# A change to a kernel

A Trainium2 kernel in Tile for eight cores. Each change is traced through the code before it is run; then its result is given, and at the end why.

## The inputs

From the reference program:

~~~python
kernel_name = 'mk_seq_preln_d1_jaxref_r4_37a244'
_drawn_inputs = setup_float32
def setup_float32(seed: int=0):
    np.random.seed(seed)
    _w = jnp.asarray
    def _L0_attn_setup():
        import jax, jax.numpy as jnp
        import numpy as np
        EPS = 1e-06
        def _feature_map(x):
            return jax.nn.elu(x) + 1.0
        key = jax.random.key(0)
        ks = jax.random.split(key, 4)
        B, L, C = (4, 2048, 256)
        s = 1.0 / np.sqrt(C)
        x = jax.random.normal(ks[0], (B, L, C), dtype=jnp.float32)
        Wq = jax.random.normal(ks[1], (C, C), dtype=jnp.float32) * s
        Wk = jax.random.normal(ks[2], (C, C), dtype=jnp.float32) * s
        Wv = jax.random.normal(ks[3], (C, C), dtype=jnp.float32) * s
        bq = jnp.zeros((C,), jnp.float32)
        bk = jnp.zeros((C,), jnp.float32)
        bv = jnp.zeros((C,), jnp.float32)
        return {'x': x, 'Wq': Wq, 'bq': bq, 'Wk': Wk, 'bk': bk, 'Wv': Wv, 'bv': bv}
    _L0_attn_in = _L0_attn_setup()
    def _L0_ffn_setup():
        import jax, jax.numpy as jnp
        import numpy as np
        D_MODEL = 256
        NUM_EXPERTS = 8
        HIDDEN = 1024
        TOP_K = 2
        key = jax.random.key(0)
        ks = jax.random.split(key, 6)
        x = jax.random.normal(ks[0], (2, 256, D_MODEL), dtype=jnp.float32)
        gate_w = jax.random.normal(ks[1], (NUM_EXPERTS, D_MODEL), dtype=jnp.float32) * (1.0 / np.sqrt(D_MODEL))
        w1 = jax.random.normal(ks[2], (NUM_EXPERTS, HIDDEN, D_MODEL), dtype=jnp.float32) * (1.0 / np.sqrt(D_MODEL))
        b1 = jax.random.normal(ks[3], (NUM_EXPERTS, HIDDEN), dtype=jnp.float32) * 0.01
        w2 = jax.random.normal(ks[4], (NUM_EXPERTS, D_MODEL, HIDDEN), dtype=jnp.float32) * (1.0 / np.sqrt(HIDDEN))
        b2 = jax.random.normal(ks[5], (NUM_EXPERTS, D_MODEL), dtype=jnp.float32) * 0.01
        return {'x': x, 'gate_w': gate_w, 'w1': w1, 'b1': b1, 'w2': w2, 'b2': b2}
    _L0_ffn_in = _L0_ffn_setup()
    _d = {'L0_attn_x': _L0_attn_in['x'], 'L0_attn_Wq': _L0_attn_in['Wq'], 'L0_attn_bq': _L0_attn_in['bq'], 'L0_attn_Wk': _L0_attn_in['Wk'], 'L0_attn_bk': _L0_attn_in['bk'], 'L0_attn_Wv': _L0_attn_in['Wv'], 'L0_attn_bv': _L0_attn_in['bv'], 'L0_ffn_gate_w': _L0_ffn_in['gate_w'], 'L0_ffn_w1': _L0_ffn_in['w1'], 'L0_ffn_b1': _L0_ffn_in['b1'], 'L0_ffn_w2': _L0_ffn_in['w2'], 'L0_ffn_b2': _L0_ffn_in['b2']}
    _x0 = _d['L0_attn_x']
    _d['L0_attn_x'] = jax.random.normal(jax.random.fold_in(jax.random.key(0), 1), (1, 4096, 256), dtype=_x0.dtype)
    del _x0
    return _d
def setup_float32(seed=0):
    import zlib
    import numpy as np
    out = dict(_drawn_inputs(seed))
    spreads = {'L0_attn_bq': (0.0, 0.8), 'L0_attn_bk': (0.0, 0.8), 'L0_attn_bv': (0.0, 0.1)}
    factors = {'L0_attn_Wq': 2.801, 'L0_ffn_b1': 8.0, 'L0_ffn_b2': 8.0}
    for name, (base, spread) in spreads.items():
        noise = np.random.default_rng([zlib.crc32(name.encode()), seed]).standard_normal(out[name].shape)
        drawn = base * np.exp(spread * noise) if base else spread * noise
        out[name] = jnp.asarray(drawn.astype(out[name].dtype))
    for name, factor in factors.items():
        out[name] = (out[name] * factor).astype(out[name].dtype)
    return out
def setup_inputs():
    return {k: jnp.asarray(v).astype(jnp.bfloat16) for k, v in setup_float32(0).items()}
~~~

## The kernel

This version passes the check below.

~~~python
import ml_dtypes
import numpy as np
from concourse import mybir
import concourse.bass as bass
from concourse.libnrt import PhysicalAddress, get_dma_mask_from_physical, logical_to_physical_core_id
BF = mybir.dt.bfloat16
F16 = mybir.dt.float16
F32 = mybir.dt.float32
I32 = mybir.dt.int32
U32 = mybir.dt.uint32
ACT = mybir.ActivationFunctionType
ALU = mybir.AluOpType
ET = mybir.EngineType
AX = mybir.AxisListType
G8 = [list(range(8))]
NE = 8
def input_shard_spec():
    c = ("core_a", "core_b", "hbm")
    return {
        "L0_attn_x": (None, c, None),
        "L0_ffn_w1": (c, None, None),
        "L0_ffn_b1": (c, None),
        "L0_ffn_w2": (c, None, None),
    }
def kernel(tc, ins, outs):
    nc = tc.nc
    x = ins["L0_attn_x"]
    out = outs[0]
    with (
        tc.sbuf_pool(name="cst", bufs=1) as cp,
        tc.sbuf_pool(name="ovl", bufs=1) as op,
        tc.psum_pool(name="gen", bufs=6) as gp,
        tc.psum_pool(name="acc", bufs=1) as qp,
    ):
        def bank(dt=F32):
            t = gp.tile([128, 512 if dt == F32 else 1024], dt, name="bank", tag="bank")
            return t
        top = [0]
        def early(name, shape, dt):
            n = 4 if dt == F32 else 2
            for d in shape[1:]:
                n *= d
            t = op.tile(shape, dt, name=name, offset=top[0])
            top[0] += (n + 31) // 32 * 32
            assert top[0] <= 32768
            return t
        RB = 65536
        RC = RB + 16384
        manual = tc.manual_schedule()
        manual.__enter__()
        xs = early("xs", [128, 4, 256], BF)
        wkv = early("wkv", [128, 2, 512], BF)
        w1s = op.tile([128, 8, 256], BF, name="w1s", offset=RB)
        wq = early("wq", [128, 2, 256], BF)
        rows = cp.tile([32, 128], BF, name="rows")
        b1r = early("b1r", [128, 1024], BF)
        w2s = op.tile([128, 2, 1024], BF, name="w2s", offset=RB + 4096)
        bkv = cp.tile([128, 512], BF, name="bkv")
        bqr = cp.tile([128, 256], BF, name="bqr")
        two = cp.tile([128, 128], BF, name="two")
        ones = cp.tile([128, 128], BF, name="ones")
        nc.vector.memset(ones[:], 1.0)
        nc.vector.memset(bkv[:], 0.0)
        nc.vector.memset(bkv[0:2, 0:256], 1.0)
        nc.vector.memset(b1r[:].bitcast(F32), 0.0)
        nc.gpsimd.memset(bqr[:], 0.0)
        nc.gpsimd.memset(bqr[0:2, :], 1.0)
        nc.vector.memset(two[:], 0.0)
        nc.vector.memset(two[0:2, :], 1.0)
        xv = x[0].rearrange("(p i) d -> p i d", p=128)
        w1v = ins["L0_ffn_w1"][0].rearrange("(n p) d -> p n d", p=128)
        for i in range(4):
            (nc.scalar if i == 3 else nc.sync).dma_start(out=xs[:, i, :], in_=xv[:, i, :])
        nc.scalar.preload_act_table_set("natural_log_exp_and_others")
        nc.scalar.dma_start(out=bkv[0:1, 0:256], in_=ins["L0_attn_bk"][:].unsqueeze(0))
        nc.scalar.dma_start(out=bkv[0:1, 256:512], in_=ins["L0_attn_bv"][:].unsqueeze(0))
        nc.sync.dma_start(out=wkv[:, :, 0:256], in_=ins["L0_attn_Wk"].rearrange("(k p) c -> p k c", p=128))
        nc.sync.dma_start(out=wkv[:, :, 256:512], in_=ins["L0_attn_Wv"].rearrange("(k p) c -> p k c", p=128))
        nc.sync.dma_start(out=w1s[:, 0:1, :], in_=w1v[:, 0:1, :])
        nc.sync.dma_start(out=b1r[0:1, :], in_=ins["L0_ffn_b1"][:, :])
        nc.sync.dma_start(out=w2s[:], in_=ins["L0_ffn_w2"][0].rearrange("(m p) h -> p m h", p=128))
        nc.sync.dma_start(out=wq[:], in_=ins["L0_attn_Wq"].rearrange("(k p) c -> p k c", p=128))
        nc.sync.dma_start(out=bqr[0:1, :], in_=ins["L0_attn_bq"][:].unsqueeze(0))
        nc.sync.dma_start(out=w1s[:, 1:8, :], in_=w1v[:, 1:8, :])
        nc.sync.dma_start(out=rows[16:32, :], in_=ins["L0_ffn_gate_w"].rearrange("e (j p) -> (e j) p", p=128))
        nc.sync.dma_start(out=rows[0:16, :], in_=ins["L0_ffn_b2"].rearrange("e (j p) -> (e j) p", p=128))
        one = ones[:]
        eps = cp.tile([128, 1], F32, name="eps")
        nc.vector.memset(eps[:], 1e-5)
        neg1 = cp.tile([128, 1], F32, name="neg1")
        nc.vector.memset(neg1[:], -1.0)
        dif = cp.tile([128, 128], F32, name="dif")
        nc.gpsimd.iota(dif[:], [[1, 128]], base=0, channel_multiplier=-1, allow_small_or_imprecise_dtypes=True)
        ident = cp.tile([128, 128], BF, name="ident")
        nc.vector.tensor_scalar(out=ident[:], in0=dif[:], scalar1=0.0, scalar2=None, op0=ALU.is_equal)
        nident = early("nident", [128, 128], BF)
        nc.vector.tensor_scalar(out=nident[:], in0=ident[:], scalar1=-1.0, scalar2=None, op0=ALU.mult)
        last = early("last", [128, 128], BF)
        nc.vector.memset(last[:], 0.0)
        nc.vector.memset(last[0:1, 127:128], 1.0)
        xn2 = [cp.tile([128, 256], BF, name=f"xn2_{i}") for i in range(4)]
        vaug = early("vaug", [128, 4, 8, 33], BF)
        epr = cp.tile([128, 8], BF, name="epr")
        hi = float(np.asarray(1e-6 / 128, dtype=ml_dtypes.bfloat16))
        nc.gpsimd.memset(epr[0:64, :], hi)
        nc.gpsimd.memset(epr[64:128, :], (1e-6 - 64 * hi) / 64)
        hdif = cp.tile([128, 4], F32, name="hdif")
        nc.gpsimd.iota(hdif[:], [[-32, 4]], base=0, channel_multiplier=1, allow_small_or_imprecise_dtypes=True)
        iota8 = cp.tile([128, 8], F32, name="iota8")
        nc.gpsimd.iota(iota8[:], [[1, 8]], base=0, channel_multiplier=0, allow_small_or_imprecise_dtypes=True)
        iota1 = cp.tile([128, 512], F16, name="iota1")
        nc.gpsimd.iota(iota1[:], [[1, 512]], base=1, channel_multiplier=0, allow_small_or_imprecise_dtypes=True)
        sid = cp.tile([128, 8], F32, name="sid")
        nc.gpsimd.iota(sid[:], [[128, 8]], base=0, channel_multiplier=1, allow_small_or_imprecise_dtypes=True)
        pm = [op.tile([128, 4, 512], BF, name=f"pm{e}", offset=32768 + 4096 * e) for e in range(NE)]
        def clear(*es):
            for e in es:
                nc.gpsimd.memset(pm[e][:].rearrange("p i c -> p (i c)").bitcast(F32), 0.0)
        clear(0, 1, 2, 3)
        pmx = cp.tile([128, 4, 1536], BF, name="pmx")
        cum = cp.tile([128, 9], F32, name="cum")
        nc.gpsimd.memset(cum[:, 0:1], 0.0)
        zer = cp.tile([128, 8], F32, name="zer")
        wte = cp.tile([128, 4, 10], BF, name="wte")
        nc.gpsimd.iota(wte[:, :, 8], [[0, 4]], base=1, channel_multiplier=1, allow_small_or_imprecise_dtypes=True)
        nc.gpsimd.iota(wte[:, :, 9], [[128, 4]], base=0, channel_multiplier=0, allow_small_or_imprecise_dtypes=True)
        nc.gpsimd.memset(zer[:], 0.0)
        for i in range(4):
            nc.gpsimd.memset(xn2[i][:, 255:256], 1.0)
        ypsum = [qp.tile([128, 512], F32, name=f"ypsum{m}") for m in range(2)]
        wide = ones[:].unsqueeze(1).to_broadcast([128, 4, 128])
        for u in range(7):
            nc.tensor.matmul(ypsum[u % 2][:].rearrange("p (a c) -> p a c", a=4), lhsT=one, rhs=wide, start=True, stop=True)
        def rstd(out, tmp, var):
            nc.scalar.activation(out=tmp, in_=var, func=ACT.Ln, bias=eps[:])
            nc.scalar.activation(out=out, in_=tmp, func=ACT.Exp, scale=-0.5)
        st = cp.tile([128, 4, 6], F32, name="st")
        mv = cp.tile([128, 4, 2], F32, name="mv")
        lnv = cp.tile([128, 4], F32, name="lnv")
        rs = cp.tile([128, 4], F32, name="rs")
        xn = early("xn", [128, 4, 256], BF)
        xnt = early("xnt", [128, 2, 512], BF)
        tbs = [bank(BF) for _ in range(2)]
        kps = [bank() for _ in range(2)]
        vps = [bank() for _ in range(2)]
        sqx = cp.tile([128, 256], F32, name="sqx")
        sx = cp.tile([128, 2], F32, name="sx")
        mx2 = cp.tile([128, 1], F32, name="mx2")
        for c, f in enumerate((ACT.Copy, ACT.Square)):
            nc.scalar.activation(out=sqx[:], in_=xs[:, 3, :], func=f, accum_out=sx[:, c:c + 1])
        for i in range(2):
            nc.vector.bn_stats(out=st[:, i, :], in_=xs[:, i, :])
        for i in range(2):
            nc.vector.bn_aggr(out=mv[:, i, :], in_=st[:, i, :])
        nc.vector.scalar_tensor_tensor(out=mx2[:], in0=sx[:, 0:1], scalar=1.0 / 65536.0, in1=sx[:, 0:1], op0=ALU.mult, op1=ALU.mult)
        nc.vector.bn_stats(out=st[:, 2, :], in_=xs[:, 2, :])
        nc.vector.scalar_tensor_tensor(out=mv[:, 3, 1:2], in0=sx[:, 1:2], scalar=1.0 / 256.0, in1=mx2[:], op0=ALU.mult, op1=ALU.subtract)
        nc.vector.bn_aggr(out=mv[:, 2, :], in_=st[:, 2, :])
        nc.vector.tensor_scalar(out=mv[:, 3, 0:1], in0=sx[:, 0:1], scalar1=1.0 / 256.0, scalar2=None, op0=ALU.mult)
        pieces = [(0, 1), (1, 2), (2, 4), (4, 6), (6, 8)]
        w1o = [op.tile([128, 2, hi - lo, 128], BF, name=f"w1o{lo}", offset=RB + 8192 + 512 * lo) for lo, hi in pieces]
        w2o = op.tile([128, 2048], BF, name="w2o", offset=RB + 12288)
        rstd(rs[:, 0:2], lnv[:, 0:2], mv[:, 0:2, 1])
        def bias(ts, b, c):
            nc.tensor.matmul(ts[b][:].rearrange("p (i c) -> p i c", i=2), lhsT=two[:], rhs=bkv[:, c:c + 256].unsqueeze(1).to_broadcast([128, 2, 256]), start=True, stop=False, skip_group_check=True)
        def project(ts, b, c):
            for u in range(2):
                for k in range(2):
                    nc.tensor.matmul(ts[b][:, u * 256:(u + 1) * 256], lhsT=xnt[:, k, b * 256 + u * 128:b * 256 + (u + 1) * 128], rhs=wkv[:, k, c:c + 256], start=False, stop=(k == 1), skip_group_check=True)
        def fold(ps, lo, n):
            v = ps.rearrange("p (k j t) -> p k j t", k=2, j=n)
            for j in range(n):
                nc.tensor.matmul(v[:, :, j, :], lhsT=w1s[:, lo + j, 255:256].to_broadcast([128, 128]), rhs=nident[:].unsqueeze(1).to_broadcast([128, 2, 128]), start=True, stop=False, skip_group_check=True)
                for k in range(2):
                    nc.tensor.matmul(v[:, k, j, :], lhsT=w1s[:, lo + j, k * 128:(k + 1) * 128], rhs=ident[:], start=False, stop=(k == 0), skip_group_check=True)
                nc.tensor.matmul(v[:, 1, j, :], lhsT=last[:], rhs=b1r[:, (lo + j) * 128:(lo + j + 1) * 128], start=False, stop=True, skip_group_check=True)
        def turn_xn(b):
            for u in range(2):
                for k in range(2):
                    nc.tensor.transpose(tbs[b][:, k * 256 + u * 128:k * 256 + u * 128 + 128], xn[:, 2 * b + u, k * 128:(k + 1) * 128], ident[:])
        bias(kps, 0, 0)
        bias(kps, 1, 0)
        rstd(rs[:, 2:4], lnv[:, 2:4], mv[:, 2:4, 1])
        ex = [early(f"ex{b}", [128, 512], BF) for b in range(2)]
        kf = early("kf", [128, 4, 256], BF)
        for i in range(4):
            nc.vector.tensor_scalar(out=xn[:, i, :], in0=xs[:, i, :], scalar1=mv[:, i, 0:1], scalar2=rs[:, i:i + 1], op0=ALU.subtract, op1=ALU.mult)
        for k in range(2):
            nc.tensor.transpose(tbs[0][:, k * 128:(k + 1) * 128], xn[:, 0, k * 128:(k + 1) * 128], ident[:])
        for k in range(2):
            nc.tensor.matmul(ypsum[1][:, k * 128:(k + 1) * 128], lhsT=xn[:, 1, k * 128:(k + 1) * 128], rhs=ident[:], start=True, stop=True)
        bias(vps, 0, 256)
        turn_xn(1)
        for u, src in enumerate((tbs[0], ypsum[1])):
            nc.scalar.activation(out=xnt[:, :, u * 128:(u + 1) * 128], in_=src[:, 0:256].rearrange("p (k t) -> p k t", k=2), func=ACT.Copy)
        nc.vector.tensor_copy(out=xnt[:, :, 256:512], in_=tbs[1][:, 0:512].rearrange("p (k t) -> p k t", k=2))
        project(kps, 0, 0)
        bias(vps, 1, 256)
        project(kps, 1, 0)
        upper = cp.tile([128, 128], BF, name="upper")
        nc.vector.tensor_scalar(out=upper[:], in0=dif[:], scalar1=0.0, scalar2=None, op0=ALU.is_gt)
        nc.vector.memset(vaug[:, :, :, 32:33], 1.0)
        hge = cp.tile([128, 4], F32, name="hge")
        nc.vector.tensor_scalar(out=hge[:], in0=hdif[:], scalar1=0.0, scalar2=None, op0=ALU.is_ge)
        hmask = cp.tile([128, 4], F32, name="hmask")
        nc.vector.scalar_tensor_tensor(out=hmask[:], in0=hdif[:], scalar=32.0, in1=hge[:], op0=ALU.is_lt, op1=ALU.mult)
        kvg = early("kvg", [128, 8, 66], F32)
        w1g = [cp.tile([128, 8, 256 * (hi - lo)], BF, name=f"w1g{lo}") for lo, hi in pieces]
        w2g = [cp.tile([128, 8, 512], BF, name=f"w2g{b}") for b in range(4)]
        coll = tc.collective(replica_groups=G8, shared_outs=[kvg[:], *[w[:] for w in w1g + w2g]], sems=10)
        cc = coll.__enter__()
        incs = {}
        def send(n, dst, src):
            incs[n] = (cc.sems[n], cc.remote_dma_broadcast_einops(dst, src, remote_sem=cc.sems[n], repeat="R p f -> S p R f"), dst)
        def recv(n):
            sem, inc, dst = incs[n]
            cc.wait_inc(sem, inc, acquire=[dst])
        fold(ypsum[0][:, 0:256], 0, 1)
        for b in range(2):
            project(vps, b, 256)
        for b in range(2):
            nc.scalar.activation(out=ex[b][:], in_=kps[b][:], func=ACT.Exp, bias=neg1[:])
            nc.vector.scalar_tensor_tensor(out=kf[:, 2 * b:2 * b + 2, :].rearrange("p i c -> p (i c)"), in0=ex[b][:], scalar=1.0, in1=kps[b][:], op0=ALU.min, op1=ALU.max)
            if b == 0:
                nc.vector.tensor_copy(out=w1o[0][:].rearrange("p k j t -> p (k j t)"), in_=ypsum[0][:, 0:256])
        send(1, w1g[0][:], w1o[0][:].rearrange("p k j t -> p (k j t)"))
        clear(4, 5)
        for b in range(2):
            nc.scalar.activation(out=vaug[:, 2 * b:2 * b + 2, :, 0:32], in_=vps[b][:].rearrange("p (i h c) -> p i h c", i=2, h=8), func=ACT.Copy)
        qf = [early(f"qf{h}", [128, 512], BF) for h in range(2)]
        exq = [early(f"exq{hh}", [128, 512], BF) for hh in range(2)]
        qps = []
        def query(hh):
            ps = bank()
            qps.append(ps)
            nc.tensor.matmul(ps[:].rearrange("p (a c) -> p a c", a=4), lhsT=bqr[:, hh * 128:(hh + 1) * 128], rhs=wide, start=True, stop=False)
            for k in range(2):
                nc.tensor.matmul(ps[:], lhsT=wq[:, k, hh * 128:(hh + 1) * 128], rhs=xnt[:, k, :], start=False, stop=(k == 1))
            nc.scalar.activation(out=exq[hh][:], in_=ps[:], func=ACT.Exp, bias=neg1[:])
        query(0)
        kvp = ypsum[1]
        for i in range(4):
            for hh in range(2):
                nc.tensor.matmul(kvp[:, hh * 256:hh * 256 + 132], lhsT=kf[:, i, hh * 128:(hh + 1) * 128], rhs=vaug[:, i, 4 * hh:4 * hh + 4, :].rearrange("p h c -> p (h c)"), start=(i == 0 and hh == 0), stop=(i == 3), skip_group_check=True)
        query(1)
        kvc = cp.tile([128, 2, 33], F32, name="kvc")
        kvv = kvp[:].rearrange("p (h c) -> p h c", h=2)
        for b in range(4):
            nc.vector.tensor_copy(out=kvc[32 * b:32 * b + 32, :, :], in_=kvv[32 * b:32 * b + 32, :, 33 * b:33 * b + 33])
        send(0, kvg[:], kvc[:].rearrange("p h c -> p (h c)"))
        def turn_w1(q, copy):
            lo, hi = pieces[q]
            n = hi - lo
            ps = bank()
            fold(ps[:, 0:256 * n], lo, n)
            flat = w1o[q][:].rearrange("p k j t -> p (k j t)")
            copy(flat, ps[:, 0:256 * n])
            return lambda: send(1 + q, w1g[q][:], flat)
        def act_copy(out, in_):
            nc.scalar.activation(out=out, in_=in_, func=ACT.Copy)
        def dve_copy(out, in_):
            nc.vector.tensor_copy(out=out, in_=in_)
        nc.vector.scalar_tensor_tensor(out=qf[0][:], in0=exq[0][:], scalar=1.0, in1=qps[0][:], op0=ALU.min, op1=ALU.max)
        rps = bank(BF)
        nc.tensor.transpose(rps[:, 0:32], rows[:], ident[0:32, 0:32])
        smf = cp.tile([128, 16], F32, name="smf")
        gt = cp.tile([128, 2, 8], BF, name="gt")
        nc.vector.tensor_copy(out=gt[:], in_=rps[:, 16:32].rearrange("p (e k) -> p k e", k=2))
        turn_w1(1, act_copy)()
        nc.scalar.activation(out=smf[:], in_=rps[:, 0:16], func=ACT.Copy)
        turn_w1(2, act_copy)()
        nc.vector.scalar_tensor_tensor(out=qf[1][:], in0=exq[1][:], scalar=1.0, in1=qps[1][:], op0=ALU.min, op1=ALU.max)
        sgp = bank()
        for k in range(2):
            nc.tensor.matmul(sgp[:, 0:8], lhsT=one, rhs=gt[:, k, :], start=(k == 0), stop=(k == 1))
        sgn = cp.tile([128, 8], F32, name="sgn")
        gc = cp.tile([128, 2, 8], F32, name="gc")
        gs = cp.tile([128, 2, 2, 8], BF, name="gs")
        nc.scalar.activation(out=sgn[:], in_=sgp[:, 0:8], func=ACT.Copy, scale=-1.0 / 256.0)
        turn_w1(3, act_copy)()
        nc.gpsimd.tensor_tensor(out=gc[:], in0=gt[:], in1=sgn[:].unsqueeze(1).to_broadcast([128, 2, 8]), op=ALU.add)
        nc.gpsimd.tensor_copy(out=gs[:, 0, :, :], in_=gc[:])
        nc.gpsimd.tensor_tensor(out=gs[:, 1, :, :], in0=gc[:], in1=gs[:, 0, :, :], op=ALU.subtract)
        def turn_w2(q, n):
            ps = bank(BF)
            for j in range(n):
                for m in range(2):
                    c = j * 256 + m * 128
                    nc.tensor.transpose(ps[:, c:c + 128], w2s[:, m, (2 * q + j) * 128:(2 * q + j + 1) * 128], ident[:])
            return ps[:, 0:256 * n]
        tb = bank(BF)
        for i in range(4):
            for k in range(2):
                nc.tensor.transpose(tb[:, k * 512 + i * 128:k * 512 + i * 128 + 128], xs[:, i, k * 128:(k + 1) * 128], ident[:])
        xt = early("xt", [128, 2, 512], BF)
        act_copy(xt[:].rearrange("p k t -> p (k t)"), tb[:])
        aps = [bank() for _ in range(4)]
        for ps in aps:
            nc.tensor.matmul(ps[:, 0:264].rearrange("p (h c) -> p h c", c=33)[:, :, 32], lhsT=one, rhs=epr[:], start=True, stop=False, skip_group_check=True)
        recv(0)
        gps = ypsum
        kvs = cp.tile([128, 66], F32, name="kvs")
        nc.vector.tensor_reduce(out=kvs[:], in_=kvg[:].rearrange("p r c -> p c r"), axis=AX.X, op=ALU.add)
        bd = cp.tile([128, 2, 4, 33], BF, name="bd")
        nc.vector.tensor_tensor(
            out=bd[:],
            in0=kvs[:].rearrange("p (h c) -> p h c", h=2).unsqueeze(2).to_broadcast([128, 2, 4, 33]),
            in1=hmask[:].unsqueeze(1).unsqueeze(3).to_broadcast([128, 2, 4, 33]),
            op=ALU.mult,
        )
        attn = early("attn", [128, 4, 256], BF)
        x1 = cp.tile([128, 4, 256], F32, name="x1")
        rden = cp.tile([128, 4, 8], F32, name="rden")
        at = early("at", [128, 2, 512], BF)
        st2 = cp.tile([128, 4, 6], F32, name="st2")
        mv2 = cp.tile([128, 4, 2], F32, name="mv2")
        mx = cp.tile([128, 4, 8], F32, name="mx")
        ix = cp.tile([128, 4, 8], U32, name="ix")
        def attend(i):
            for hh in range(2):
                nc.tensor.matmul(aps[i][:, hh * 132:(hh + 1) * 132], lhsT=qf[hh][:, i * 128:(i + 1) * 128], rhs=bd[:, hh, :, :].rearrange("p b c -> p (b c)"), start=False, stop=True, skip_group_check=True)
        sums = cp.tile([128, 2, 2], F32, name="sums")
        def invert(i):
            den = aps[i][:, 0:264].rearrange("p (h c) -> p h c", c=33)[:, :, 32]
            if i < 2:
                nc.vector.reciprocal(out=rden[:, i, :], in_=den)
            else:
                nc.scalar.activation(out=rden[:, i, :], in_=den, func=ACT.Ln)
        def normal(i):
            pv = aps[i][:, 0:264].rearrange("p (h c) -> p h c", c=33)
            nc.vector.tensor_tensor(out=attn[:, i, :].rearrange("p (h c) -> p h c", c=32), in0=pv[:, :, 0:32], in1=rden[:, i, :].unsqueeze(2).to_broadcast([128, 8, 32]), op=ALU.mult)
            if i == 3:
                nc.vector.bn_stats(out=st2[:, 0, :], in_=x1[:, 0, :])
            eng = nc.vector if i == 3 else nc.gpsimd
            if i == 3:
                eng.scalar_tensor_tensor(out=x1[:, i, :], in0=xs[:, i, :], scalar=1.0, in1=attn[:, i, :], op0=ALU.mult, op1=ALU.add, accum_out=sums[:, 0, i - 2:i - 1])
            else:
                eng.tensor_tensor(out=x1[:, i, :], in0=xs[:, i, :], in1=attn[:, i, :], op=ALU.add)
        def stats2(i):
            nc.vector.bn_stats(out=st2[:, i, :], in_=x1[:, i, :])
            nc.vector.bn_aggr(out=mv2[:, i, :], in_=st2[:, i, :])
        sq = cp.tile([128, 256], F32, name="sq")
        m2 = cp.tile([128, 2], F32, name="m2")
        def sums2(i):
            if i == 2:
                nc.scalar.activation(out=sq[:], in_=x1[:, i, :], func=ACT.Copy, accum_out=sums[:, 0, i - 2:i - 1])
            nc.scalar.activation(out=sq[:], in_=x1[:, i, :], func=ACT.Square, accum_out=sums[:, 1, i - 2:i - 1])
        def gate(i):
            tb = bank(BF)
            for k in range(2):
                nc.tensor.transpose(tb[:, k * 128:k * 128 + 128], attn[:, i, k * 128:(k + 1) * 128], ident[:])
            nc.scalar.activation(out=at[:, :, i * 128:(i + 1) * 128], in_=tb[:, 0:256].rearrange("p (k t) -> p k t", k=2), func=ACT.Copy)
        def gate1(i):
            for k in range(2):
                for c in range(2):
                    nc.tensor.matmul(gps[i // 2][:, (i % 2) * 8:(i % 2) * 8 + 8], lhsT=at[:, k, i * 128:(i + 1) * 128], rhs=gs[:, c, k, :], start=False, stop=(k == 1 and c == 1), skip_group_check=True)
        def top2(b):
            for u in range(2):
                nc.vector.max(out=mx[:, 2 * b + u, :], in_=gps[b][:, u * 8:(u + 1) * 8])
            for u in range(2):
                nc.vector.max_index(out=ix[:, 2 * b + u, :], in_max=mx[:, 2 * b + u, :], in_values=gps[b][:, u * 8:(u + 1) * 8])
        for i in range(4):
            attend(i)
        def gate0():
            for i in range(4):
                for k in range(2):
                    for c in range(2):
                        nc.tensor.matmul(gps[i // 2][:, (i % 2) * 8:(i % 2 + 1) * 8], lhsT=xt[:, k, i * 128:(i + 1) * 128], rhs=gs[:, c, k, :], start=(i % 2 == 0 and k == 0 and c == 0), stop=False, skip_group_check=True)
        scratch = bank()
        def fill(n):
            for _ in range(n):
                nc.tensor.matmul(scratch[:].rearrange("p (a c) -> p a c", a=4), lhsT=one, rhs=wide, start=True, stop=True)
        for i in range(4):
            invert(i)
        nc.scalar.activation(out=rden[:, 2:4, :], in_=rden[:, 2:4, :], func=ACT.Exp, scale=-1.0)
        for i in range(4):
            normal(i)
        clear(6, 7)
        nc.gpsimd.memset(pmx[:, 0:2, 0:1024].bitcast(F32), 0.0)
        gate0()
        gate(0)
        gate(1)
        gate(2)
        gate1(0)
        gate(3)
        gate1(1)
        fill(1)
        gate1(2)
        gate1(3)
        sums2(3)
        sums2(2)
        nc.vector.bn_aggr(out=mv2[:, 0, :], in_=st2[:, 0, :])
        top2(0)
        top2(1)
        sel = cp.tile([128, 4, 2, 8], BF, name="sel")
        nc.vector.tensor_tensor(out=sel[:], in0=iota8[:].unsqueeze(1).unsqueeze(1).to_broadcast([128, 4, 2, 8]), in1=ix[:, :, 0:2].unsqueeze(3).to_broadcast([128, 4, 2, 8]), op=ALU.is_equal)
        ss = cp.tile([128, 4, 8], BF, name="ss")
        nc.vector.tensor_tensor(out=ss[:], in0=sel[:, :, 0, :], in1=sel[:, :, 1, :], op=ALU.add)
        turn_w1(4, act_copy)()
        rk = bank()
        for u in range(2):
            nc.tensor.matmul(rk[:, 0:32].rearrange("p (i e) -> p i e", e=8), lhsT=upper[:], rhs=sel[:, :, u, :], start=(u == 0), stop=False, skip_group_check=True)
        for i in range(4):
            hi = 8 - i
            for u in range(2):
                nc.tensor.matmul(rk[:, (i + 1) * 8:hi * 8].rearrange("p (i e) -> p i e", e=8), lhsT=one, rhs=sel[:, i:i + 1, u, :].to_broadcast([128, hi - 1 - i, 8]), start=False, stop=(i == 3 and u == 1), skip_group_check=True)
        t1 = turn_w2(0, 4)
        t2 = turn_w2(2, 4)
        scratch = bank()
        fill(2)
        rsel = cp.tile([128, 4, 8], F32, name="rsel")
        nc.vector.bn_stats(out=st2[:, 1, :], in_=x1[:, 1, :])
        nc.vector.scalar_tensor_tensor(out=rsel[:], in0=rk[:, 0:32].rearrange("p (i e) -> p i e", e=8), scalar=1.0, in1=ss[:], op0=ALU.add, op1=ALU.mult)
        nc.vector.bn_aggr(out=mv2[:, 1, :], in_=st2[:, 1, :])
        dl = cp.tile([128, 4], F32, name="dl")
        lnv2 = cp.tile([128, 4], F32, name="lnv2")
        rs2 = cp.tile([128, 4], F32, name="rs2")
        nc.vector.scalar_tensor_tensor(out=m2[:], in0=sums[:, 0, :], scalar=1.0 / 65536.0, in1=sums[:, 0, :], op0=ALU.mult, op1=ALU.mult)
        nc.vector.tensor_scalar(out=mv2[:, 2:4, 0], in0=sums[:, 0, :], scalar1=1.0 / 256.0, scalar2=None, op0=ALU.mult)
        nc.vector.scalar_tensor_tensor(out=mv2[:, 2:4, 1], in0=sums[:, 1, :], scalar=1.0 / 256.0, in1=m2[:], op0=ALU.mult, op1=ALU.subtract)
        nc.vector.tensor_tensor_scan(out=cum[:, 1:9], data0=rk[:, 32:40], data1=zer[:], initial=0.0, op0=ALU.add, op1=ALU.add)
        cnt = cp.tile([128, 40], I32, name="cnt")
        nc.vector.tensor_scalar(out=cnt[:, 0:32], in0=rk[:, 32:64], scalar1=1.0, scalar2=None, op0=ALU.max)
        nc.vector.tensor_copy(out=cnt[:, 32:40], in_=cum[:, 0:8])
        rstd(rs2[:], lnv2[:], mv2[:, :, 1])
        nmr = cp.tile([128, 4], F32, name="nmr")
        dls = cp.tile([128, 4], F32, name="dls")
        e21 = cp.tile([128, 4], F32, name="e21")
        def onehot0(i):
            w = 128 * (i + 1)
            nc.vector.tensor_scalar(out=pm[0][:, i, 0:w], in0=iota1[:, 0:w], scalar1=rsel[:, i, 0:1], scalar2=None, op0=ALU.is_equal)
        onehot0(0)
        onehot0(1)
        nc.vector.scalar_tensor_tensor(out=nmr[:], in0=mv2[:, :, 0], scalar=-1.0, in1=rs2[:], op0=ALU.mult, op1=ALU.mult)
        for i in range(2):
            nc.scalar.activation(out=xn2[i][:, 0:255], in_=x1[:, i, 0:255], func=ACT.Identity, bias=nmr[:, i:i + 1], scale=rs2[:, i:i + 1])
        act_copy(w2o[:, 0:512], t1[:, 0:512])
        onehot0(2)
        onehot0(3)
        for i in (2, 3):
            nc.vector.tensor_scalar(out=xn2[i][:, 0:255], in0=x1[:, i, 0:255], scalar1=mv2[:, i, 0:1], scalar2=rs2[:, i:i + 1], op0=ALU.subtract, op1=ALU.mult)
        engs = (ET.PE, ET.Activation, ET.DVE)
        eng = {ET.PE: nc.tensor, ET.Activation: nc.scalar, ET.DVE: nc.vector}
        why = "counts are sums of 512 zeros and ones"
        sr = {}
        _, ns = nc.values_load_multi_w_load_instructions(cnt[0:1, 0:24], engines=engs, min_val=1, max_val=512, skip_runtime_bounds_check_because=why)
        for en in engs:
            for g in range(2 if en == ET.Activation else 4):
                for e in range(4 * g, 4 * g + 4):
                    sr[en, e] = eng[en].shape_register(e)
                eng[en].move_shape([sr[en, e] for e in range(4 * g, 4 * g + 4)], [[(1, ns[e + 8 * (e > 7)])] for e in range(4 * g, 4 * g + 4)])
        _, offr = nc.values_load_multi_w_load_instructions(cnt[0:1, 32:40], engines=(ET.Activation, ET.DVE, ET.Pool), min_val=0, max_val=1024, skip_runtime_bounds_check_because=why)
        def pe(ap, e):
            return ap.shape_from_register(sr[ET.PE, e])
        def ac(ap, e):
            return ap.shape_from_register(sr[ET.Activation, e])
        def dv(ap, e):
            return ap.shape_from_register(sr[ET.DVE, e])
        for q in range(5):
            recv(1 + q)
        def onehot(e):
            for i in range(4 if e else 0):
                u = e if i > 1 else 8 + e
                nc.vector.tensor_scalar(out=dv(pm[e][:, i, :], u), in0=dv(iota1[:], u), scalar1=rsel[:, i, e:e + 1], scalar2=None, op0=ALU.is_equal)
            nc.gpsimd.tensor_copy(out=pmx[:, 0:2, bass.ds(offr[e], 256)], in_=pm[e][:, 0:2, 0:256])
            nc.gpsimd.tensor_copy(out=pmx[:, 2:4, bass.ds(offr[e], 512)], in_=pm[e][:, 2:4, :])
        xg = cp.tile([128, 2, NE, 512], BF, name="xg")
        hs = [op.tile([128, 8, 512], BF, name=f"h{e}", offset=8192 * e if e < 6 else RC + 8192 * (e - 6)) for e in range(NE)]
        def gather(e):
            for m in range(2):
                ps = ypsum[m]
                for i, u in ((3, e), (2, 24 + e), (1, 8 + e), (0, 16 + e)) if e > 1 else ((2, e), (3, e), (1, 8 + e), (0, 8 + e)):
                    nc.tensor.matmul(pe(ps[:], u), lhsT=xn2[i][:, m * 128:(m + 1) * 128], rhs=pe(pm[e][:, i, :], u), start=(i == (3 if e > 1 else 2)), stop=(i == 0), skip_group_check=True)
                nc.scalar.activation(out=ac(xg[:, m, e, :], e), in_=ac(ps[:], e), func=ACT.Copy)
        def levels(*us):
            for u in us:
                sr[ET.PE, u] = nc.tensor.shape_register(u)
            nc.tensor.move_shape([sr[ET.PE, u] for u in us], [[(1, ns1[u - 16] if u < 24 else ns[u - 16])] for u in us])
        def layer1(e):
            h = hs[e]
            for j in range(8):
                if j == 3 and e == 0:
                    gather(1)
                    levels(18, 19, 20, 21)
                if j == 6 and e == 0:
                    gather(2)
                if (e, j) in ((1, 2), (2, 2)):
                    q = e + 1
                    act_copy(w2o[:, q * 512:(q + 1) * 512], t2[:, (q % 2) * 512:(q % 2 + 1) * 512])
                    send(6 + q, w2g[q][:], w2o[:, q * 512:(q + 1) * 512])
                ps = bank()
                for k in range(2):
                    q = (0, 1, 2, 2, 3, 3, 4, 4)[j]
                    lo, hi = pieces[q]
                    c = (k * (hi - lo) + j - lo) * 128
                    nc.tensor.matmul(pe(ps[:], e), lhsT=w1g[q][:, e, c:c + 128], rhs=pe(xg[:, k, e, :], e), start=(k == 0), stop=(k == 1))
                if j in ((0, 1, 3, 5, 7) if e < 6 else (0, 2, 4, 6)):
                    nc.scalar.activation(out=ac(h[:, j, :], e), in_=ac(ps[:], e), func=ACT.Relu)
                else:
                    nc.vector.tensor_scalar(out=dv(h[:, j, :], e), in0=dv(ps[:], e), scalar1=0.0, scalar2=None, op0=ALU.max)
        wt = cp.tile([128, 4, 2], F32, name="wt")
        dn = cp.tile([128, 4], F32, name="dn")
        wa = cp.tile([128, 2, 4, 8], F32, name="wa")
        ge = cp.tile([128, 2, 8, 8], F32, name="ge")
        own = cp.tile([128, 8, 8], F32, name="own")
        def weigh():
            nc.vector.tensor_tensor(out=dl[:], in0=mx[:, :, 1], in1=mx[:, :, 0], op=ALU.subtract)
            nc.vector.tensor_tensor(out=dls[:], in0=dl[:], in1=rs2[:], op=ALU.mult)
            nc.scalar.activation(out=e21[:], in_=dls[:], func=ACT.Exp)
            for c in range(2):
                nc.vector.tensor_tensor(out=ge[:, c, :, :], in0=sid[:].unsqueeze(2).to_broadcast([128, 8, 8]), in1=cum[:, c:c + 8].unsqueeze(1).to_broadcast([128, 8, 8]), op=ALU.is_ge)
        def weigh2():
            nc.vector.tensor_scalar(out=dn[:], in0=e21[:], scalar1=1.0, scalar2=None, op0=ALU.add)
            nc.vector.reciprocal(out=wt[:, :, 0], in_=dn[:])
            nc.vector.tensor_tensor(out=wt[:, :, 1], in0=e21[:], in1=wt[:, :, 0], op=ALU.mult)
        def weigh3():
            for c in range(2):
                nc.vector.tensor_tensor(out=wa[:, c, :, :], in0=sel[:, :, c, :], in1=wt[:, :, c:c + 1].to_broadcast([128, 4, 8]), op=ALU.mult)
            nc.vector.tensor_tensor(out=wte[:, :, 0:8], in0=wa[:, 0, :, :], in1=wa[:, 1, :, :], op=ALU.add)
            nc.vector.tensor_tensor(out=own[:], in0=ge[:, 0, :, :], in1=ge[:, 1, :, :], op=ALU.subtract)
        onehot(0)
        levels(26, 27, 28, 29)
        levels(30, 31)
        gather(0)
        _, ns1 = nc.values_load_multi_w_load_instructions(cnt[0:1, 24:32], engines=(ET.PE,), min_val=1, max_val=512, skip_runtime_bounds_check_because=why)
        send(6, w2g[0][:], w2o[:, 0:512])
        onehot(1)
        dve_copy(w2o[:, 512:1024], t1[:, 512:1024])
        send(7, w2g[1][:], w2o[:, 512:1024])
        for e in range(NE):
            if e + 2 < NE:
                onehot(e + 2)
            layer1(e)
            if e in (1, 2, 3):
                (weigh, weigh2, weigh3)[e - 1]()
            if 2 < e + 2 < NE:
                gather(e + 2)
            if e == 0:
                levels(22, 23)
        for q in range(6, 9):
            recv(q)
        ys = [op.tile([128, 1536], BF, name=f"ys{m}", offset=RB + 8192 + 3072 * m) for m in range(2)]
        pwt = op.tile([128, 8, 512], BF, name="pwt", offset=RB)
        wsl = cp.tile([128, 8], F32, name="wsl")
        tid = cp.tile([128, 8], F32, name="tid")
        wsm = cp.tile([128, 8, 8], F32, name="wsm")
        yb = [ypsum, [bank(), bank()]]
        nc.scalar.activation(out=yb[1][0][:].rearrange("p (a c) -> p a c", a=4), in_=wide, func=ACT.Copy)
        nc.vector.memset(yb[1][1][:], 0.0)
        groups = [(0, 1, 4), (0, 4, 8), (1, 1, 8), (2, 1, 8), (3, 1, 8)]
        every = [op.tile([128, hi - lo, 256], BF, name=f"every{g}", offset=8192 * (i + 1) + 512 * (lo - 1)) for g, (i, lo, hi) in enumerate(groups)]
        wps = bank()
        order = [1, 2, 3, 4, 5, 6, 7, 0]
        def second(n, m, j):
            e = order[n]
            b = j // 2
            c = (j % 2) * 256 + m * 128
            nc.tensor.matmul(pe(yb[n % 2][m][:], e), lhsT=w2g[b][:, e, c:c + 128], rhs=pe(hs[e][:, j, :], e), start=(j == 0), stop=(j == 7))
        for j0, j1 in ((0, 6), (6, 8)):
            for m in range(2):
                for j in range(j0, j1):
                    second(0, m, j)
            if not j0:
                for j in range(6):
                    second(1, 0, j)
                recv(9)
                coll.__exit__(None, None, None)
        for n, e in enumerate(order):
            for m in range(2):
                for j in range(8 if n == 0 else 6 if n == 1 and m == 0 else 0, 8):
                    second(n, m, j)
                    js = range(4 * j - 24, 4 * j - 20) if n == 1 and m == 0 else (j,)
                    for u in js if n in (1, 2) else ():
                        t, i = divmod((n - 1) * 16 + m * 8 + u, 4)
                        nc.tensor.matmul(wps[:, t * 10:t * 10 + 10], lhsT=pmx[:, i, t * 128:(t + 1) * 128], rhs=wte[:, i, :], start=(t == 0 and i == 0), stop=(i == 3), skip_group_check=True)
                b = smf[:, e * 2 + m:e * 2 + m + 1]
                dst = ys[m][:, bass.ds(offr[e], 512)] if e else dv(ys[m][:, 0:512], 0)
                src = yb[n % 2][m][:] if e else dv(yb[n % 2][m][:], 0)
                if m == 0 or n in (3, 4):
                    if not e:
                        dst, src = ac(ys[m][:, 0:512], 0), ac(yb[n % 2][m][:], 0)
                    nc.scalar.activation(out=dst, in_=src, func=ACT.Identity, bias=b)
                else:
                    nc.vector.tensor_scalar(out=dst, in0=src, scalar1=b, scalar2=None, op0=ALU.add)
            if n == 2:
                pw = wps[:, 0:80].rearrange("p (s e) -> p s e", e=10)
                nc.vector.tensor_reduce(out=tid[:], in_=pw[:, :, 8:10], axis=AX.X, op=ALU.add)
                nc.vector.tensor_tensor(out=wsm[:], in0=pw[:, :, 0:8], in1=own[:], op=ALU.mult)
                nc.vector.tensor_reduce(out=wsl[:], in_=wsm[:], axis=AX.X, op=ALU.add)
            for q in {2: (6, 7, 0, 1), 3: (2, 3), 4: (4, 5)}.get(n, ()):
                (nc.gpsimd if q > 5 else nc.vector).tensor_scalar(out=pwt[:, q, :], in0=iota1[:], scalar1=tid[:, q:q + 1], scalar2=wsl[:, q:q + 1], op0=ALU.is_equal, op1=ALU.mult)
        yn = op.tile([128, 2, 8, 128], BF, name="yn", offset=40960)
        for g in (1, 0):
            for m in range(2):
                ps = bank(BF)
                for u in range(4):
                    nc.tensor.transpose(ps[:, u * 128:(u + 1) * 128], ys[m][:, (4 * g + u) * 128:(4 * g + u + 1) * 128], ident[:])
                (dve_copy if m == g else act_copy)(yn[:, m, 4 * g:4 * g + 4, :], ps[:, 0:512].rearrange("p (s t) -> p s t", s=4))
        slots = (4, 5, 6, 7, 0, 1, 2, 3)
        res = [cp.tile([128, 256], BF, name=f"res{i}") for i in range(4)]
        for m in range(2):
            for s in slots:
                nc.tensor.matmul(ypsum[m][:, 0:128], lhsT=pwt[:, s, 0:128], rhs=yn[:, m, s, :], start=(s == 4), stop=(s == 3))
            nc.vector.tensor_tensor(out=res[0][:, m * 128:(m + 1) * 128], in0=x1[:, 0, m * 128:(m + 1) * 128], in1=ypsum[m][:, 0:128], op=ALU.add)
        ob = [None] + [bank() for _ in range(3)]
        for i in range(1, 4):
            for s in slots:
                nc.tensor.matmul(ob[i][:, 0:256].rearrange("p (m d) -> p m d", m=2), lhsT=pwt[:, s, i * 128:(i + 1) * 128], rhs=yn[:, :, s, :], start=(s == 4), stop=(s == 3))
            nc.vector.tensor_tensor(out=res[i][:], in0=x1[:, i, :], in1=ob[i][:, 0:256], op=ALU.add)
        manual.__exit__(None, None, None)
        def home(arm):
            lg, node = arm.logical, arm.node_id_4
            to = logical_to_physical_core_id(lg - lg % 8, node, trn_type="TRN2")
            return lg % 8, PhysicalAddress.from_phys(to, node_id=node), to
        def mask(lg, node):
            a = logical_to_physical_core_id(lg, node, trn_type="TRN2")
            b = logical_to_physical_core_id(lg - lg % 8, node, trn_type="TRN2")
            return get_dma_mask_from_physical(a, b)
        with tc.collective(replica_groups=G8, shared_outs=[w[:] for w in every], sems=len(groups)) as cc:
            ov = out[0].rearrange("(r p i) d -> p r i d", r=8, p=128)
            for arm in tc.SwitchCoreId([ET.Pool, ET.SP], n=512):
                r, pa, to = home(arm)
                if r:
                    for g, (i, lo, hi) in enumerate(groups):
                        if lo <= r < hi:
                            cc.remote_dma(every[g][:, r - lo, :], res[i][:], remote_sem=cc.sems[g], pid=pa.pnc, routing_id=pa.rid, dma_engine_mask=mask(arm.logical, arm.node_id_4))
                else:
                    cc.wait_entry_barrier(synchronizes=[w[:] for w in every])
                    for g, (i, lo, hi) in enumerate(groups):
                        total = sum(mask(arm.logical + q, arm.node_id_4).bit_count() for q in range(lo, hi))
                        cc.wait_inc(cc.sems[g], total, acquire=[every[g][:]])
                    nc.sync.dma_start(out=ov[:, 0, 0, :], in_=res[0][:])
                    nc.sync.dma_start(out=ov[:, 0, 1, :], in_=res[1][:])
                    for g, (i, lo, hi) in enumerate(groups):
                        nc.sync.dma_start(out=ov[:, lo:hi, i, :], in_=every[g][:])
                        if 0 < g < 3:
                            nc.sync.dma_start(out=ov[:, 0, g + 1, :], in_=res[g + 1][:])
~~~

## The check

Each version is built for the chip and then run in the instruction-level simulator with its race detector on. The run must end, and the outputs must be finite and agree with the reference within bounds. A version can fail by a data race, a semaphore race, a deadlock, NaN or inf, wrong values, a read of memory that it has not written, or a refusal by the build. The simulator fills memory that was never written with NaN and refuses most reads of bytes that still belong to an earlier tile. Tile gives a tile its slot at its first write; tiles of one tag take their slots in the order in which the code first writes them, while other ready work may be reordered; a deadlock over slots is found when the kernel is built.

## Change 1, to the kernel above

~~~diff
--- before.py
+++ after.py
@@ -261,12 +261,12 @@
         def dve_copy(out, in_):
             nc.vector.tensor_copy(out=out, in_=in_)
         nc.vector.scalar_tensor_tensor(out=qf[0][:], in0=exq[0][:], scalar=1.0, in1=qps[0][:], op0=ALU.min, op1=ALU.max)
+        turn_w1(1, dve_copy)()
         rps = bank(BF)
         nc.tensor.transpose(rps[:, 0:32], rows[:], ident[0:32, 0:32])
         smf = cp.tile([128, 16], F32, name="smf")
         gt = cp.tile([128, 2, 8], BF, name="gt")
-        nc.vector.tensor_copy(out=gt[:], in_=rps[:, 16:32].rearrange("p (e k) -> p k e", k=2))
-        turn_w1(1, act_copy)()
+        nc.scalar.activation(out=gt[:], in_=rps[:, 16:32].rearrange("p (e k) -> p k e", k=2), func=ACT.Copy)
         nc.scalar.activation(out=smf[:], in_=rps[:, 0:16], func=ACT.Copy)
         turn_w1(2, act_copy)()
         nc.vector.scalar_tensor_tensor(out=qf[1][:], in0=exq[1][:], scalar=1.0, in1=qps[1][:], op0=ALU.min, op1=ALU.max)
@@ -561,13 +561,14 @@
                 for j in range(j0, j1):
                     second(0, m, j)
             if not j0:
-                for j in range(6):
-                    second(1, 0, j)
+                for m in range(2):
+                    for j in range(6):
+                        second(1, m, j)
                 recv(9)
                 coll.__exit__(None, None, None)
         for n, e in enumerate(order):
             for m in range(2):
-                for j in range(8 if n == 0 else 6 if n == 1 and m == 0 else 0, 8):
+                for j in range((8, 6, 0)[min(n, 2)], 8):
                     second(n, m, j)
                     js = range(4 * j - 24, 4 * j - 20) if n == 1 and m == 0 else (j,)
                     for u in js if n in (1, 2) else ():
~~~

### Trace

1. The hunks, in order.
   - Hunk 1a: `turn_w1(1, dve_copy)()` now runs before `rps = bank(BF)`. It touches pool tag "bank" (6 slots), `w1o[1]`, `w1g[1]`, `cc.sems[2]` and the VectorE queue.
   - Hunk 1b: `gt` is evacuated from `rps` by ScalarE instead of VectorE.
   - Hunk 2a: the early part of `second` for n=1 covers m=0 and m=1, j 0..5, before `recv(9)`; it touches `yb[1][0]`, `yb[1][1]`.
   - Hunk 2b: the j loop starts at `(8, 6, 0)[min(n, 2)]`. The `js` line is unchanged.

2. Bank tag order around hunk 1. The first writes are tbs (2), kps (2), vps (2), then query(0), query(1). Before: rps, turn_w1(1), turn_w1(2), sgp. After: turn_w1(1), rps, turn_w1(2), sgp. With six slots, query(0) and query(1) reuse the tbs slots, turn_w1(1) likely takes kps[0]'s and rps takes kps[1]'s or vps[0]'s. The last readers of kps are the `kf` ops and those of vps the `vaug` copies, traced earlier. Nothing waits on a later instruction, and the new VectorE copy follows `qf[0]` and the `kvc` copies, all earlier in order.

3. Does the fold on PE need something VectorE produces later? `fold` for lo=1 reads `w1s[:, 1]`, `ident`, `nident`, `last`, `b1r`, all written earlier. PE runs fold, VectorE copies, then PE runs the rps transpose. No cycle forms.

4. Is the `gt` copy legal on ScalarE? Source `rps[:, 16:32]` is BF16 in PSUM, starting at byte 32; the Trainium skill's PSUM page allows ScalarE reads of any dtype at a multiple of the element size. The view "p (e k) -> p k e" has shape [128, 2, 8], matching `gt`. Output is BF16 in SBUF. Copy of BF16 values is exact. The later readers, the `sgp` matmuls and the gpsimd `gc`, depend on the tile `gt`, and Tile places the waits.

5. Do `gt` and `smf` reading the same bank collide? Both are now on ScalarE, which is one queue; the earlier form had two engines there. `rps` has no other reader.

6. Do sends keep semaphores distinct? `send(1 + q, ...)` with q=1 uses sems[2]; send order is 1, 0, 2, 3, 4 before and after, and `recv` looks up `incs[n]` per index. The counts are unchanged.

7. Hunk 2, j ranges. n=0: 8 to 8, none, as before (`8 if n == 0`). n=1, both m: 6, 7. n≥2: 0..7. For n=1, m=1, j 0..5 has moved to the early block, so each bank still gets j=0 with `start=(j == 0)` first and j=7 last. Accumulation is complete: 6+2 matmuls per bank.

8. The side product: does the wps loop still cover every (t, i)? It issues inside the j loop. For n=1, m=0: j=6 gives range(0,4), j=7 gives range(4,8), so u=0..7, `divmod(u, 4)`, t=0,1. For n=1, m=1: `js` is `(j,)`, since the condition requires `m == 0`. With j now only 6 and 7, u is 6, 7, indices 8+6=14 and 8+7=15, so t=3, i=2 and i=3. Indices 8..13 (t=2, i=0..3; t=3, i=0,1) are never issued. For n=2: m=0 gives 16..23, m=1 gives 24..31, complete.

9. Does anything else issue those six? `second` itself does not touch `wps`; the early block calls only `second`. The only `wps` matmuls are in that loop. So `wps[:, 20:30]` (t=2) gets no matmul after `wps = bank()`, and t=3 gets only two of four terms.

10. What reads it? At n == 2, `pw = wps[:, 0:80]` feeds `tensor_reduce(out=tid[:], in_=pw[:, :, 8:10])` and `tensor_tensor(out=wsm[:], in0=pw[:, :, 0:8], ...)`. Both read s=2, columns 20..29, which this tile never wrote. The slot held earlier "bank" tiles (layer-1 outputs), so the bytes are an earlier tile's, and the simulator refuses such a read. Had the read been permitted, t=3 would still lose tokens from i=0 and 1.

11. Is the early m=1 block itself safe? `yb[1][1]` is zeroed by `nc.vector.memset(yb[1][1][:], 0.0)` before, and `w2g[b]` for b 0..2 follows recv(6..8), j 0..5. Only b=3 waits for recv(9). `hs[2]` is written. That place closes.

12. Weighing: hunk 1 is a legal reordering. Hunk 2 drops six routing matmuls on every schedule; the first consequence met is the `tid` reduce reading columns 20..29 of `wps`, unwritten by this tile. Wrong values would come only after that. Forecast: a refused read of another tile's bytes.

Verdict before the run: it reads memory that it has not written, or goes out of bounds (chance of passing: 3 in 100).

### Result

The version read memory that it had not written, or went out of bounds.

~~~text
concourse.bass_interp.WorkerFailure: Worker process crashed during simulation: 1 (exit code 1), 2 (exit code 1), 3 (exit code 1), 4 (exit code 1), 5 (exit code 1), 7 (exit code 1), 8 (exit code 1)
Worker 1 raised RuntimeError: Attempt to read data for psum tensor bank_1152 (id: 97) accessed memory that's potentially conflicting with
- bank_1118 (line 36, id: 91)
(The other workers' errors are in this exception's `raised`, and on stderr.)
~~~

## Why change 1 failed

Another version passed the same check. Against the failing version:

~~~diff
--- before.py
+++ after.py
@@ -570,7 +570,7 @@
             for m in range(2):
                 for j in range((8, 6, 0)[min(n, 2)], 8):
                     second(n, m, j)
-                    js = range(4 * j - 24, 4 * j - 20) if n == 1 and m == 0 else (j,)
+                    js = range(4 * j - 24, 4 * j - 20) if n == 1 else (j,)
                     for u in js if n in (1, 2) else ():
                         t, i = divmod((n - 1) * 16 + m * 8 + u, 4)
                         nc.tensor.matmul(wps[:, t * 10:t * 10 + 10], lhsT=pmx[:, i, t * 128:(t + 1) * 128], rhs=wte[:, i, :], start=(t == 0 and i == 0), stop=(i == 3), skip_group_check=True)
~~~

The message names a PSUM tile only as `bank_1152` (id 97). The pair is likely `wps` over a layer-1 tile: if ids start at 1 with the two `ypsum` tiles, `wps` is the 95th `bank()` tile, hence 97, and 91 is `layer1(7)`'s j=4 tile, six earlier in a six-slot tag.

The change starts the n=1, m=1 loop at j=6, but `js = range(4 * j - 24, 4 * j - 20) if n == 1 and m == 0 else (j,)` still gives m=1 one index per j. So u is 6 and 7 only, and `divmod(16 * 0 + 8 + u, 4)` issues 14 and 15. Indices 8 to 13 vanish: t=2 (columns 20 to 29) is never written, and t=3 lacks i=0 and 1. At n == 2 the VectorE reads of `pw` for `tid` and `wsm` touch those columns, which still hold the earlier tile's bytes. The deciding rule is the check's stated refusal of such a read.

The original line ran j from 0 for m=1, so u covered 0 to 7. Dropping `and m == 0` gives u 0 to 3 and 4 to 7 again: a cure.

A chip would be harmed (not run): the PSUM page says `first_mm` clears bits, not data, so stale columns are readable and the routing is wrong.

The trace in hindsight. The forecast was right, by the right cause: step 8 decided it, with 9 and 10.

Step 2 is false: "The first writes are tbs (2), kps (2), vps (2)". The code writes `bias(kps, 0, 0)` and `bias(kps, 1, 0)` first, then `tbs[0]`, `vps[0]`, `tbs[1]`, `vps[1]`.

Step 12 is false: "the `tid` reduce reading columns 20..29". With `pw[:, :, 8:10]` it reads columns 28 and 29 of t=2; `wsm` reads 20 to 27. Step 10's "Both read s=2, columns 20..29" has the same slip: it holds only for the two reads taken together.

The passing version keeps hunk 1 and the early m=1 block, which settles for the check that both were sound. The t=3 loss is cured too.

To carry over. When a matmul loop's start index is raised because part of it is issued earlier, recount every side job that borrows the same index, and list the columns its reader takes against those still written.
